# A change to a kernel

A Trainium2 kernel in raw Bass. Each change is traced through the code before it is run; then its result is given, and at the end why.

## The kernel

This version passes the check below. Parts that the changes do not touch are left out, as marked.

~~~python
import concourse.bass as bass
from concourse import mybir
from contextlib import ExitStack
fp32 = mybir.dt.float32
fp32r = mybir.dt.float32r
bf16 = mybir.dt.bfloat16
int32 = mybir.dt.int32
ALU = mybir.AluOpType
ACT = mybir.ActivationFunctionType
AX = mybir.AxisListType
P = 128
PASSES = ((0, 0), (0, 1), (1, 0))
def wait(eng, sem, value):
    if not (isinstance(value, int) and value <= 0):
        eng.wait_ge(sem, value)
def xattn_moe_kernel(nc, x, ctx, taps, skip, gate_w, w_gate, w_up, w_down, sw_gate, sw_up, sw_down, out):
    B, ROWS, L = x.shape
    H = taps.shape[0]
    HD = ROWS // H
    E, _, I = w_gate.shape
    IS = sw_gate.shape[1]
    CAP, TOPK, EPS = 256, 4, 1e-5
    T = B * ROWS
    LB = L // P
    GH = 4
    GR = GH * HD
    NG = H // GH
    TR = P // B
    TT = GR // TR
# ... lines 30 to 34 left out
    SJ = -(-IS // P)
    SK = [min(P, IS - j * P) for j in range(SJ)]
    ORDER = [SJ - 1] + list(range(SJ - 1))
    REST = SK[-1]
    UP = IS + E
# ... lines 40 to 56 left out
    with es:
        def sem(name):
            return es.enter_context(nc.semaphore(name))
        arena_bytes = (nc.sbuf_bytes_remaining - 256) // 32 * 32
        arena = es.enter_context(nc.sbuf_tensor("arena", [P, arena_bytes // 4], fp32))
        arena_base = nc.sbuf_base - arena_bytes
        cursor = [arena_base]
        def place(name, shape, dt):
            size = 1
            for n in shape[1:]:
                size *= n
            size = -(-size * (2 if dt == bf16 else 4) // 32) * 32
            t = nc.alloc_sbuf_tensor_at(name, shape, dt, offset=cursor[0])
            cursor[0] += size
            assert cursor[0] <= arena_base + arena_bytes, (name, cursor[0])
            return t
        ident = place("ident", [P, P], fp32)
        same_b = place("same_b", [P, P], bf16)
        before_in_b = place("before_in_b", [P, P], bf16)
        earlier_b = place("earlier_b", [P, P], bf16)
        later_row = place("later_row", [P, P], bf16)
        col_i = place("col_i", [P, P], int32)
        colmod_i = place("colmod_i", [P, P], int32)
        row_i = place("row_i", [P, 3], int32)
        row_f = place("row_f", [P, 3], fp32)
        iota_c = place("iota_c", [P, P], bf16)
        tok_i = place("tok_i", [P, TE], int32)
        carrier = place("carrier", [P, 3], fp32)
        carrier_d = place("carrier_d", [P, 2], fp32)
        half_neg = place("half_neg", [P, TT], fp32)
        logits = place("logits", [P, NG, TT * E], fp32)
        lgT = place("lgT", [P, GT], fp32)
        xstat = place("xstat", [P, TT, 6], fp32)
        xmv = place("xmv", [P, TT, 2], fp32)
        xve = place("xve", [P, TT], fp32)
        xrs = place("xrs", [P, TT], fp32)
        xnm = place("xnm", [P, TT], fp32)
        xnb = place("xnb", [P, TT], fp32)
        tstat = place("tstat", [P, TT, 6], fp32)
        tmv = place("tmv", [P, TT, 2], fp32)
        tve = place("tve", [P, TT], fp32)
        trs = place("trs", [P, TT], fp32)
        tnm = place("tnm", [P, TT], fp32)
        tnb = place("tnb", [P, TT], fp32)
        shared_at = cursor[0]
        sw = place("sw", [P, LB, 2, UP + IS], fp32r)
        sd = place("sd", [P, SJ, 2, L], fp32r)
        xT = place("xT", [P, LB, 2, GT], fp32r)
        sil = place("sil", [P, 2, CAP], fp32)
        mid = place("mid", [P, 2, CAP], fp32)
        stage_at = cursor[0]
        midh = place("midh", [P, SJ, CAP], fp32r)
        midl = place("midl", [P, SJ, CAP], fp32r)
        ffn_end = cursor[0]
        cursor[0] = stage_at
        sw_raw = place("sw_raw", [P, 2, 2 * IS], fp32)
        cursor[0] = ffn_end
        yo = place("yo", [P, TT, L], fp32)
        x1 = place("x1", [P, 2, TT, L], fp32)
        xn = place("xn", [P, TT, L], fp32)
        zone = cursor[0]
        x_t = place("x_t", [P, 3, TT, L], fp32)
        spare_at = cursor[0] - TT * L * 4
        c_t = place("c_t", [P, TT, L], fp32)
        xq = place("xq", [P, TT, L], fp32)
        kT = place("kT", [P, 2, LB, GR * B], fp32)
        spare_end = cursor[0] - LB * GR * B * 4
        qT = place("qT", [P, 2, LB, GR * B], fp32)
        kv = place("kv", [P, 2, LB, PW], fp32)
        kv_more = []
        kvh_at = cursor[0]
        kvh = place("kvh", [P, 2, LB, PW], fp32r)
        kvl = place("kvl", [P, 2, LB, PW], fp32r)
        kvl_end = cursor[0]
        for n in range(2):
            cursor[0] = kvh_at + (2 * n + 1) * LB * PW * 4
            kv_more.append(place(f"kv_more{n}", [P, LB, PW], fp32))
        assert cursor[0] == kvl_end
        toep = [place(f"toep{n}", [P, 2, L], fp32r) for n in range(2)]
        oT = place("oT", [P, LB, GR * B], fp32)
        prod_at = cursor[0]
        prod = place("prod", [P, 2, LB, HD * B // 2, HD, 2], fp32)
        cursor[0] = prod_at
        tap_rows = place("tap_rows", [H, L], fp32)
        pad = place("pad", [H, TW], fp32)
        padhl = place("padhl", [H, 2, TW], fp32r)
        skip_t = place("skip_t", [H, 1], fp32)
        gate_rows = place("gate_rows", [E, L], fp32)
        PADW = E + 8
        cursor[0] = spare_at
        scp = place("scp", [P, NT, PADW], fp32)
        rep = place("rep", [P, NT, PADW], fp32)
        top8 = place("top8", [P, NT, 8], fp32)
        r_max = place("r_max", [P, NT], fp32)
        r_sum = place("r_sum", [P, NT], fp32)
        r_rec = place("r_rec", [P, NT], fp32)
        chosen = place("chosen", [P, TE], fp32)
        reset = place("reset", [P, TE], fp32)
        wt = place("wt", [P, TE], fp32)
        wtmp = place("wtmp", [P, TE], fp32)
        wrest = place("wrest", [P, TE], fp32)
        V = place("V", [P, TE, 6], bf16)
        run = place("run", [P, TE], fp32)
        excl_b = place("excl_b", [P, TE], bf16)
        tot_b = place("tot_b", [P, TE], bf16)
        chosen_b = place("chosen_b", [P, TE], bf16)
        assert cursor[0] <= spare_end
        cursor[0] = zone
        VH = place("VH", [P, TE, HALVES, 6], bf16)
        in_half = place("in_half", [P, HALVES, TE], bf16)
        assert cursor[0] <= spare_at
        cursor[0] = spare_end
        ew0 = place("ew0", [P, LB, 2, 2 * I], fp32r)
        ed0 = place("ed0", [P, EJ, 2, L], fp32r)
        raw_w0 = place("raw_w0", [P, LB, 2 * I], fp32)
        raw_d0 = place("raw_d0", [P, EJ, L], fp32)
        xg = [place(f"xg{k}", [P, HALVES, L], fp32) for k in range(2)]
        onehot = place("onehot", [P, NT, P], bf16)
        rank = place("rank", [P, TE], fp32)
        rank_in = place("rank_in", [P, TE], fp32)
        slot_f = place("slot_f", [P, HALVES, 6], fp32)
        slot_a = place("slot_a", [P, HALVES], fp32)
        slot_b = place("slot_b", [P, HALVES], fp32)
        slot_rows = place("slot_rows", [P, E, HALVES], int32)
        slot_wts = place("slot_wts", [P, E, HALVES], fp32)
        cursor[0] = shared_at
        raw_w = [raw_w0, place("raw_w1", [P, LB, 2 * I], fp32)]
        raw_d = [raw_d0, place("raw_d1", [P, EJ, L], fp32)]
        ew = [ew0, place("ew1", [P, LB, 2, 2 * I], fp32r)]
        assert cursor[0] <= shared_at + LB * 2 * (UP + IS) * 4
        ed = [ed0, place("ed1", [P, EJ, 2, L], fp32r)]
        xgT = [xT, place("xgT1", [P, LB, 2, CAP], fp32r)]
        def raw_down(piece):
            return x1[:, 1, :, :] if piece == LB + 1 else yo[:]
        yb = es.enter_context(nc.psum_tensor("yb", [P, LB, 512], fp32))
        gu = es.enter_context(nc.psum_tensor("gu", [P, 2, 512], fp32))
        mb = es.enter_context(nc.psum_tensor("mb", [P, 2, 512], fp32))
# ... lines 194 to 210 left out
        gate_t, gate_h, gate_l = sem("gate_t"), sem("gate_h"), sem("gate_l")
# ... lines 212 to 215 left out
        c_tr, q_tr = sem("c_tr"), sem("q_tr")
        k_ev, q_ev = sem("k_ev"), sem("q_ev")
        kv0_m = sem("kv0_m")
        kv_m, kv_l = sem("kv_m"), sem("kv_l")
# ... lines 220 to 252 left out
        def raw_shared(piece):
            if piece == 2:
                return x1[:].rearrange("p a t l -> p (a t l)")[:, 0:2 * IS]
            return sw_raw[:, piece % 2 if piece < 2 else 0, :]
        def whole(n):
            return isinstance(n, int) and n < GH
# ... lines 259 to 262 left out
        def by_halves(n):
            return isinstance(n, int) and n < GH
# ... lines 265 to 271 left out
        def _(sp):
# ... lines 273 to 288 left out
            def load_shared(piece):
                if piece < LB:
                    rows = slice(piece * P, (piece + 1) * P)
                    sp.dma_start(raw_shared(piece)[:, 0:IS], sw_gate[rows, :]).then_inc(swraw_in[piece], 16)
                    sp.dma_start(raw_shared(piece)[:, IS:2 * IS], sw_up[rows, :]).then_inc(swraw_in[piece], 16)
                else:
                    for h in range(2):
# ... lines 296 to 298 left out
                        if j == SJ - 1:
                            sp.dma_start(raw_down(piece)[REST:2 * REST, h, :], sw_down[j * P:IS, :])\
# ... lines 301 to 305 left out
            def steps(g, heads, post, chunk, ahead):
                for hl in range(GH):
                    if heads:
                        n = GH * g + hl
                        if not (isinstance(n, int) and n + 2 >= H):
                            sp.wait_ge(conv, n + 1)
                            load_toep(n + 2, hl % 2)
                    if hl == 0 and post:
                        store(xn_g, xn, g - 1, t_nrm, xn_out, TT * (g - 1))
                    if hl == 0 and chunk:
                        store(out_g, yo, g - 2, dn_ok, out_out, TT * (g - 2))
                    if hl == 1 and ahead:
                        wait(sp, x1_ok, TT * g)
                        wait(sp, c_tr, TT * (g + 2))
# ... lines 320 to 328 left out
            sp.wait_ge(c_tr, TT)
# ... lines 330 to 346 left out
            sp.wait_ge(c_tr, TT * 2)
# ... lines 348 to 361 left out
            sp.wait_ge(c_tr, TT * 3)
# ... lines 363 to 406 left out
        def _(pe):
# ... lines 408 to 411 left out
            def convolve(n, hl, between=None):
                s = hl % 2
                if whole(n):
                    if n == 0:
                        pe.wait_ge(kv0_m, 2)
                    else:
                        pe.wait_ge(kv_m, n)
                    pe.wait_ge(first_in[n], 16)
                else:
                    pe.wait_ge(kv_h, n + 1 - GH)
                    pe.wait_ge(kv_l, n + 1 - GH)
                    pe.wait_ge(toep_in[s], 16 * ((n - GH - s) // 2 + 1) if isinstance(n, int)
                               else n * 8 - (8 * GH - 16 + 8 * s))
                wait(pe, d_half if by_halves(n) else d_mul, n)
                for lb in range(LB):
                    if by_halves(n) and lb == LB // 2:
                        last.then_inc(conv_half, 1)
                        if between:
                            between(0)
                        wait(pe, d_mul, n)
                    if whole(n):
                        for m in range(lb + 1):
                            d = (LB - 1 - lb + m) * P
                            last = pe.matmul(yb[:, lb, 0:PW], toep[s][:, n // 2, d:d + P].bitcast(fp32),
                                             whole_kv(n)[:, m, :], start=(m == 0), stop=(m == lb))
                        continue
                    steps = [(m, a, b) for m in range(lb + 1) for a, b in PASSES]
                    for i, (m, a, b) in enumerate(steps):
                        d = (LB - 1 - lb + m) * P
                        rhs = (kvh, kvl)[b]
                        last = pe.matmul(yb[:, lb, 0:PW], toep[s][:, a, d:d + P], rhs[:, s, m, :],
                                         start=(i == 0), stop=(i == len(steps) - 1))
                last.then_inc(conv, 1)
            def prep_ctx(g):
                pe.wait_ge(ctx_in, 32 * g + 32)
                wait(pe, n_l, TT * (g - 1))
                for t in range(TT):
                    wait(pe, q_ev, TT * (g - 1) + t + 1)
                    transposes(mb[:, t, :], lambda c: c_t[:, t, c * P:(c + 1) * P]).then_inc(c_tr, 1)
            def prep_q(g):
                wait(pe, lg_ok, g - 1)
                for t in range(TT):
                    pe.wait_ge(x_nrm, TT * g + t + 1)
                    pe.wait_ge(k_ev, TT * g + t + 1)
                    transposes(mb[:, t, :], lambda c: xq[:, t, (LB - 1 - c) * P:(LB - c) * P]).then_inc(q_tr, 1)
            def mixed_out(g, nq):
                pe.wait_ge(d_sum, GH * (g + 1))
                for t in range(TT):
                    wait(pe, q_ev, TT * nq + t + 1)
                    last = transposes(mb[:, t, :], lambda c: oT[:, LB - 1 - c, t * P:(t + 1) * P])
                    last.then_inc(o_tr, 1)
            def normalised(g):
                for t in range(TT):
                    pe.wait_ge(t_nrm, TT * g + t + 1)
                    pe.wait_ge(x1_ok, TT * g + t + 1)
                    transposes(mb[:, t, :], lambda c: xn[:, t, c * P:(c + 1) * P]).then_inc(n_tr, 1)
            def router_waits(g):
                pe.wait_ge(lgT_ok, g + 1)
                pe.wait_ge(n_l, TT * g + TT)
                if not isinstance(g, int) or g < NG - 1:
                    pe.wait_ge(k_ev, TT * g + TT * 2)
            def router(g):
                at = SK[-1]
                for t in range(TT):
                    last = pe.transpose(mb[:, 1, t * E:(t + 1) * E], lgT[at:at + E, t * P:(t + 1) * P],
                                        ident[at:at + E, at:at + E])
                last.then_inc(lg_tr, 1)
            def gate_up(g, i):
                j = ORDER[i]
                if isinstance(g, int) and g == 0 and i == 0:
# ... lines 482 to 492 left out
                for u in range(2):
                    m = SK[j] + (E if j == SJ - 1 and u == 0 else 0)
                    for c in range(LB):
                        for a, b in PASSES:
                            col = u * UP + j * P
                            last = pe.matmul(gu[0:m, i % 2, u * GT:(u + 1) * GT], sw[:, c, a, col:col + m],
# ... lines 499 to 501 left out
            def down(g, tiles=range(TT), chunks=range(-1, SJ - 1)):
                last_chunk = isinstance(g, int) and g == NG - 1
                if isinstance(g, int) and g == 0:
# ... lines 505 to 513 left out
                    if -1 in chunks:
                        pe.matmul(gu[:, t, :], midh[0:2 * REST, SJ - 1, cols], sd[0:2 * REST, SJ - 1, 0, :],
                                  start=True, stop=False)
                        pe.matmul(gu[:, t, :], midh[0:2 * REST, SJ - 1, cols], sd[0:2 * REST, SJ - 1, 1, :],
                                  start=False, stop=False)
                    for j in chunks:
                        if j < 0:
                            continue
                        if last_chunk and t == 0 and j == SJ - 2:
                            pe.wait_ge(mid_h, SJ * g + SJ)
                            pe.wait_ge(last_l, 2)
                        for a, b in PASSES:
                            last = pe.matmul(gu[:, t, :], (midh, midl)[a][:, j, cols], sd[:, j, b, :],
                                             start=False, stop=(j == SJ - 2 and (a, b) == PASSES[-1]))
                    if SJ - 2 in chunks:
                        last.then_inc(dn_mm, 1)
            def steps(g, prep, post, chunk):
                convolve(GH * g, 0)
                if post:
                    mixed_out(g - 1, g)
                if chunk:
                    down(g - 2)
                if post and chunk:
                    normalised(g - 1)
                convolve(GH * g + 1, 1)
                if post and not chunk:
                    normalised(g - 1)
                if prep:
                    prep_ctx(g + 1)
                if post:
                    gate_up(g - 1, 0)
                    gate_up(g - 1, 1)
                convolve(GH * g + 2, 2)
                if post:
                    router_waits(g - 1)
                    gate_up(g - 1, 2)
                    router(g - 1)
                    gate_up(g - 1, 3)
                if prep:
                    prep_q(g + 1)
                convolve(GH * g + 3, 3)
                if post:
                    gate_up(g - 1, 4)
                    gate_up(g - 1, 5)
# ... lines 558 to 574 stand in the diff
            with pe.Fori(3, NG - 1) as g:
                steps(g, True, True, True)
            steps(NG - 1, False, True, True)
            mixed_out(NG - 1, NG - 1)
            down(NG - 2, [0])
            down(NG - 2, [1], range(-1, 2))
            normalised(NG - 1)
            down(NG - 2, [1], range(2, SJ - 1))
            gate_up(NG - 1, 0)
            router_waits(NG - 1)
            router(NG - 1)
            for i in range(1, 3):
                gate_up(NG - 1, i)
            pe.wait_ge(rt_c, 1)
            for lhs, rhs in ((before_in_b, chosen_b), (same_b, excl_b), (earlier_b, tot_b)):
                last = pe.matmul(yb[:, 0, 0:TE], lhs[:], rhs[:], start=(lhs is before_in_b),
                                 stop=(lhs is earlier_b))
            last.then_inc(rt_mm, 1)
            gate_up(NG - 1, 3)
            gate_up(NG - 1, 4)
            def slots(e):
                pe.wait_ge(oh_ok, e + 1)
                wait(pe, sl_cp, e)
                for t in range(NT):
                    col = e * NT + t
                    last = pe.matmul(yb[:, 2, 0:HALVES * 6], onehot[:, t, :],
                                     VH[:, bass.ds(col, 1), :, :].rearrange("p a h c -> p (a h c)"),
                                     start=(t == 0), stop=(t == NT - 1))
                last.then_inc(sl_mm, 1)
            def rows_t(e, k):
                pe.wait_ge(rows_in[k], 16 * HALVES * ((e - k) // 2) + 16 * HALVES if isinstance(e, int)
                           else e * (8 * HALVES) + (16 - 8 * k) * HALVES)
                for h in range(HALVES):
                    wait(pe, g_l, HALVES * e - HALVES + h + 1)
                    transposes(yb[:, h, :], lambda c: xg[k][:, h, c * P:(c + 1) * P]).then_inc(g_tr, 1)
            def expert_gu(e, k, j):
                m = EK[j]
                if j == 0:
                    pe.wait_ge(ew_h, LB * e + LB)
                    pe.wait_ge(ew_l, LB * e + LB)
                    pe.wait_ge(g_h, HALVES * e + HALVES)
                    pe.wait_ge(g_l, HALVES * e + HALVES)
                if isinstance(e, int) and e == 0 and j < TT:
                    pe.wait_ge(dn_ok, TT * (NG - 1) + j + 1)
# ... lines 619 to 627 left out
            def expert_down(e, k):
# ... lines 629 to 632 left out
                for h in range(HALVES):
                    wait(pe, e_ok, HALVES * e - HALVES + h + 1)
                    for j in range(EJ):
                        for a, b in PASSES:
                            lhs = (midh, midl)[a]
                            last = pe.matmul(mb[:, h, :], lhs[0:EK[j], EJ * k + j, h * P:(h + 1) * P],
# ... lines 639 to 641 left out
            def last_down(e, k):
                pe.wait_ge(ed_h, e + 1)
                pe.wait_ge(ed_l, e + 1)
                for j in range(EJ):
                    pe.wait_ge(e_midh, EJ * e + j + 1)
                    pe.wait_ge(e_midl, EJ * e + j + 1)
                    for h in range(HALVES):
                        if j == 0:
                            pe.wait_ge(e_ok, HALVES * e - HALVES + h + 1)
                        for a, b in PASSES:
                            lhs = (midh, midl)[a]
                            last = pe.matmul(mb[:, h, :], lhs[0:EK[j], EJ * k + j, h * P:(h + 1) * P],
# ... lines 654 to 685 left out
        def _(act):
            def split_shared(piece):
                if piece < LB:
                    act.wait_ge(swraw_in[piece], 32)
                    raw = raw_shared(piece)
                    act.activation(sw[:, piece, 0, 0:IS], raw[:, 0:IS], ACT.Copy)
                    act.activation(sw[:, piece, 0, UP:UP + IS], raw[:, IS:2 * IS], ACT.Copy).then_inc(sw_h, 1)
# ... lines 693 to 715 left out
            def evacuate(dst, g, arrived, signal, free, free_at):
                for t in range(TT):
                    act.wait_ge(arrived, TT * g + t + 1)
                    wait(act, free, free_at)
                    tile = dst[:, bass.ds(g % 2, 1), :, t * P:(t + 1) * P].rearrange("p s c w -> p (s c) w")
                    act.activation(tile, mb[:, t, :].rearrange("p (c w) -> p c w", c=LB), ACT.Copy).then_inc(signal, 1)
            def round_kv(n, s):
                act.wait_ge(kv_m, n)
                if isinstance(n, int) and n == GH + 1:
# ... lines 725 to 742 left out
            def round_tokens(g):
                for t in range(TT):
                    act.wait_ge(n_tr, TT * g + t + 1)
                    wait(act, gu_mm, SJ * g)
                    act.activation(xT[:, :, 0, t * P:(t + 1) * P], mb[:, t, :].rearrange("p (c k) -> p c k", c=LB),
                                   ACT.Copy).then_inc(n_h, 1)
            def keep_scores(g):
                act.wait_ge(lg_tr, g + 1)
                act.activation(logits[:, bass.ds(g, 1), :].rearrange("p a e -> p (a e)"), mb[:, 1, 0:TT * E],
# ... lines 752 to 756 left out
            def steps(g, prep, post, extra=()):
                for piece in extra[0:1]:
                    split_shared(piece)
                early = isinstance(g, int) and g == 1
# ... lines 761 to 765 left out
                if early:
                    round_kv(GH * g + 2, 0)
                if not prep:
                    exponents(0)
                for piece in extra[1:2]:
                    split_shared(piece)
                if not early:
                    round_kv(GH * g + 3, 1)
                if prep:
                    evacuate(kT, g + 1, c_tr, k_ev, kv_m, GH * g - 1)
                if post:
                    for i in range(2):
                        silu(g - 1, i)
                        round_mid(g - 1, i)
                if early:
                    round_kv(GH * g + 3, 1)
                if prep and not early:
                    round_kv(GH * g + 4, 0)
                if prep:
                    norm_q(g + 1)
                if post:
                    keep_scores(g - 1)
                for piece in extra[2:3]:
                    if piece:
                        split_shared(piece)
                if post:
                    for i in range(2, 4):
                        silu(g - 1, i)
                        round_mid(g - 1, i)
                        if early and i == 2:
                            round_kv(GH * g + 4, 0)
                if prep:
                    evacuate(qT, g + 1, q_tr, q_ev, d_mul, GH * g)
                    round_kv(GH * g + 5, 1)
                for piece in extra[3:4]:
                    split_shared(piece)
                if post:
                    for i in range(4, 6):
                        silu(g - 1, i)
                        round_mid(g - 1, i)
            act.dma_start(tap_rows[:], taps).then_inc(taps_in, 16)
            act.dma_start(skip_t[:], skip.rearrange("(h a) -> h a", a=1)).then_inc(taps_in, 16)
            act.wait_ge(pad_whole, 1)
            act.dma_start(first_dram, pad[0:GH, :]).then_inc(first_out, 16)
# ... lines 810 to 822 stand in the diff
            evacuate(qT, 1, q_tr, q_ev, d_mul, 0)
            round_kv(GH + 1, 1)
            steps(1, True, True, (4, 5, None, 6))
            steps(2, True, True)
            with act.Fori(3, NG - 1) as g:
                steps(g, True, True)
            steps(NG - 1, False, True)
            norm_tokens(NG - 1)
            round_tokens(NG - 1)
            silu(NG - 1, 0)
            keep_scores(NG - 1)
            exponents(1)
            def split_w(e, k, c):
                act.wait_ge(raw_in[k], 32 * ((e - k) // 2) + 32 if isinstance(e, int) else e * 16 + (32 - 16 * k))
                wait(act, e_mm, EJ * e - EJ)
                act.activation(ew[k][:, c, 0, :], raw_w[k][:, c, :], ACT.Copy).then_inc(ew_h, 1)
            def split_d(e, k):
                act.wait_ge(rawd_in[k], 32 * ((e - k) // 2) + 32 if isinstance(e, int) else e * 16 + (32 - 16 * k))
                wait(act, e_dn, HALVES * e - HALVES)
                act.activation(ed[k][:, 0:2, 0, :], raw_d[k][:, 0:2, :], ACT.Copy)
                act.activation(ed[k][0:EK[2], 2, 0, :], raw_d[k][0:EK[2], 2, :], ACT.Copy).then_inc(ed_h, 1)
            def weigh(e, k):
                if isinstance(e, int) and e == 0:
                    act.wait_ge(out_out, 16 * TT * NG)
                    act.wait_ge(xn_out, 16 * TT * NG)
                act.wait_ge(sl_ok, e + 1)
                for h in range(HALVES):
                    act.wait_ge(e_dn, HALVES * e + h + 1)
                    wait(act, added, 16 * HALVES * (e - 1))
                    act.activation(weighed[k][:, h, :], mb[:, h, :], ACT.Copy, scale=slot_wts[:, e, h:h + 1]).then_inc(e_ok, 1)
            def round_rows(e, k):
                for h in range(HALVES):
                    act.wait_ge(g_tr, HALVES * e + h + 1)
                    wait(act, e_mm, EJ * e - EJ)
                    act.activation(xgT[k][:, :, 0, h * P:(h + 1) * P],
                                   yb[:, h, :].rearrange("p (c n) -> p c n", c=LB), ACT.Copy).then_inc(g_h, 1)
            def e_silu(e, k, j):
                m, s = EK[j], (EJ * k + j) % 2
                act.wait_ge(e_mm, EJ * e + j + 1)
                wait(act, e_mid, EJ * e + j - 1)
                act.activation(sil[0:m, s, :], egu[j][0:m, 0:CAP], ACT.Silu).then_inc(e_sil, 1)
            def e_round(e, k, j):
                m, s = EK[j], (EJ * k + j) % 2
                act.wait_ge(e_mid, EJ * e + j + 1)
# ... lines 867 to 909 left out
        def _(pool):
# ... lines 911 to 937 left out
            def pairs(n, g, hl):
                s = hl % 2
                pool.wait_ge(k_ev, TT * g + TT)
                if isinstance(n, int) and GH <= n < GH + 2:
                    pool.wait_ge(conv, n - GH + 1)
                elif not whole(n):
                    pool.wait_ge(kv_h, n - 1 - GH)
                    pool.wait_ge(kv_l, n - 1 - GH)
                to = whole_kv(n) if whole(n) else kv[:, s, :, :]
                src = kT[:, bass.ds(g % 2, 1), :, hl * HD * B:(hl + 1) * HD * B].rearrange("p s c w -> p (s c) w")
                for d in range(HD):
                    w = (HD - d) * B
                    last = pool.tensor_tensor(to[:, :, POFF[d]:POFF[d] + w], src[:, :, 0:w],
                                              src[:, :, d * B:HD * B], ALU.mult)
                last.then_inc(kv_m, 1)
            def low_kv(n, s):
                pool.wait_ge(kv_h, n + 1 - GH)
                if isinstance(n, int) and n == GH + 1:
# ... lines 956 to 958 left out
                pool.wait_ge(kv_m, n)
                pool.tensor_tensor(kvl[:, s, :, :], kv[:, s, :, :], kvh[:, s, :, :].bitcast(fp32), ALU.subtract)\
                    .then_inc(kv_l, 1)
            def low_mid(g, i):
# ... lines 963 to 965 left out
                wait(pool, dn_mm, TT * g)
                pool.tensor_tensor(midl[0:m, j, :], mid[0:m, i % 2, :], midh[0:m, j, :].bitcast(fp32), ALU.subtract)\
                    .then_inc(mid_l, 1)
            def split_shared(piece):
                pool.wait_ge(sw_h, piece + 1)
                for to, at in ((0, 0), (UP, IS)):
                    last = pool.tensor_tensor(sw[:, piece, 1, to:to + IS], raw_shared(piece)[:, at:at + IS],
                                              sw[:, piece, 0, to:to + IS].bitcast(fp32), ALU.subtract)
                last.then_inc(sw_lp, 1)
            def steps(g, prep, post, chunk):
                if chunk:
                    low_mid(g - 2, 4)
                    low_mid(g - 2, 5)
                if post and not chunk:
                    inverse_t(g - 1)
                    split_shared(3)
                pairs(GH * g + 2, g, 2)
                if post and chunk:
                    inverse_t(g - 1)
                low_kv(GH * g + 2, 0)
                pairs(GH * g + 3, g, 3)
                low_kv(GH * g + 3, 1)
                if prep and not (post and not chunk):
                    pairs(GH * g + 4, g + 1, 0)
                if post:
                    low_mid(g - 1, 1)
                if prep:
                    inverse_x(g + 1)
                    if post and not chunk:
                        pairs(GH * g + 4, g + 1, 0)
                    low_kv(GH * g + 4, 0)
                    pairs(GH * g + 5, g + 1, 1)
                if post:
                    low_mid(g - 1, 2)
                    low_mid(g - 1, 3)
                if prep:
                    low_kv(GH * g + 5, 1)
            pool.wait_ge(k_ev, TT)
            for d in range(3, HD):
                w = (HD - d) * B
                last = pool.tensor_tensor(kv[:, 0, :, POFF[d]:POFF[d] + w], kT[:, 0, :, 0:w],
                                          kT[:, 0, :, d * B:HD * B], ALU.mult)
            last.then_inc(kv0_m, 1)
            inverse_x(0)
# ... lines 1010 to 1019 stand in the diff
            steps(1, True, True, False)
            steps(2, True, True, True)
            with pool.Fori(3, NG - 1) as g:
                steps(g, True, True, True)
            steps(NG - 1, False, True, True)
            low_mid(NG - 2, 4)
            low_mid(NG - 2, 5)
            inverse_t(NG - 1)
            parts = [0]
            def weights(i):
                tiles = ROUND[i]
                w, left = by_tile(wt, tiles), by_tile(wrest, tiles)
                part = lambda c: V[:, :, c:c + 1].rearrange("p (e n) a -> p n (e a)", n=NT)[:, tiles, :]
                def step(ins):
                    parts[0] += 1
                    ins.then_inc(rt_step, 1)
                    pool.wait_ge(rt_step, parts[0])
                pool.wait_ge(rt_go, i + 1)
                step(pool.tensor_tensor(w, scp[:, tiles, 0:E],
                                        r_rec[:, tiles].unsqueeze(2).broadcast_to([P, width(tiles), E]), ALU.mult))
                step(pool.tensor_copy(part(3), w))
                step(pool.tensor_tensor(left, w, part(3), ALU.subtract))
                step(pool.tensor_copy(part(4), left))
                step(pool.tensor_tensor(w, left, part(4), ALU.subtract))
                pool.tensor_copy(part(5), w).then_inc(rt_w, 1)
            weights(0)
            pool.wait_ge(conv, H)
            pool.wait_ge(d_sum, H)
            pool.wait_ge(o_tr, TT * NG)
            pool.wait_ge(n_l, TT * NG)
            for k in range(2):
                pool.memset(xg[k][:], 0.0).then_inc(xg_zero, 1)
            pool.wait_ge(xg_zero, 2)
            def gather(e, k):
                pool.wait_ge(sl_ok, e + 1)
                wait(pool, g_tr, HALVES * e - HALVES)
                wait(pool, carried[0], e)
                pool.memset(carrier[:, 0:1], 0.0).then_inc(carried[0], 1)
                for h in range(HALVES):
                    pool.indirect_dma_start(xg[k][:, h, :], None, xn_dram,
                                            bass.IndirectOffsetOnAxis(slot_rows[:, e, h:h + 1], 0),
                                            bounds_check=T - 1, oob_is_err=False).then_inc(rows_in[k], 16)
            def scatter(e, k):
                wait(pool, added, 16 * HALVES * e)
                if isinstance(e, int) and e == 0:
# ... lines 1065 to 1091 left out
        def _(dve):
# ... lines 1093 to 1097 left out
            def split_shared(piece):
                dve.wait_ge(sw_h, piece + 1)
                if piece < LB:
                    for to, at in ((0, 0), (UP, IS)):
                        last = dve.tensor_tensor(sw[:, piece, 1, to:to + IS], raw_shared(piece)[:, at:at + IS],
                                                 sw[:, piece, 0, to:to + IS].bitcast(fp32), ALU.subtract)
                    last.then_inc(sw_l, 1)
                else:
                    for h in range(2):
                        j = 2 * (piece - LB) + h
                        m = SK[j] if j < SJ - 1 else 2 * REST
                        last = dve.tensor_tensor(sd[0:m, j, 1, :], raw_down(piece)[0:m, h, :],
                                                 sd[0:m, j, 0, :].bitcast(fp32), ALU.subtract)
# ... lines 1111 to 1130 left out
            def multiply(n, g, hl):
                s = hl % 2
                dve.wait_ge(conv_half if by_halves(n) else conv, n + 1)
                dve.wait_ge(q_ev, TT * g + TT)
                wait(dve, d_sum, n - 1)
                q = qT[:, bass.ds(g % 2, 1), :, hl * HD * B:(hl + 1) * HD * B].rearrange("p s c w -> p (s c) w")
# ... lines 1137 to 1152 left out
            def add_up(n, g, hl):
                s = hl % 2
                dve.wait_ge(d_mul, n + 1)
                wait(dve, o_tr, TT * g)
                dve.tensor_reduce(oT[:, :, hl * HD * B:(hl + 1) * HD * B].rearrange("p c (a u) -> p c a u", u=2),
                                  prod[:, s, :, :, :, :].rearrange("p c a i u -> p c a u i"), AX.X, ALU.add)\
                    .then_inc(d_sum, 1)
            def add_x(g):
                if isinstance(g, int) and g == 0:
                    low_done(dve, 2)
                for t in range(TT):
                    dve.wait_ge(o_tr, TT * g + t + 1)
                    wait(dve, dn_ok, TT * (g - 1))
                    dve.tensor_tensor(x1_tile(g, t), mb[:, t, ::-1], x_tile(g, t), ALU.add).then_inc(x1_ok, 1)
# ... lines 1167 to 1170 left out
            def low_tokens(g):
                for t in range(TT):
# ... lines 1173 to 1175 left out
                    dve.tensor_tensor(xT[:, :, 1, cols], mb[:, t, :].rearrange("p (c n) -> p c n", c=LB),
                                      xT[:, :, 0, cols].bitcast(fp32), ALU.subtract).then_inc(n_l, 1)
# ... lines 1178 to 1186 left out
            def low_rest(g):
                dve.wait_ge(mid_h, SJ * g + 1)
                wait(dve, dn_mm, TT * g)
                dve.tensor_tensor(midh[REST:2 * REST, SJ - 1, :], mid[0:REST, 0, :],
                                  midh[0:REST, SJ - 1, :].bitcast(fp32), ALU.subtract).then_inc(rest_l, 1)
            def low_mid(g, i):
# ... lines 1193 to 1195 left out
                dve.tensor_tensor(midl[:, j, :], mid[:, i % 2, :], midh[:, j, :].bitcast(fp32), ALU.subtract)\
# ... lines 1197 to 1202 left out
            def scores(i):
# ... lines 1204 to 1207 left out
                dve.tensor_tensor(rep[:, tiles, 0:E], src,
                                  r_max[:, tiles].unsqueeze(2).broadcast_to([P, width(tiles), E]),
                                  ALU.subtract).then_inc(rt, 1)
            def start_round_one():
                dve.wait_ge(c_tr, TT * NG)
                dve.wait_ge(q_tr, TT * NG)
                dve.wait_ge(kv_m, GH * (NG - 1) - 1)
# ... lines 1215 to 1240 left out
                for t in range(tiles.start, tiles.stop):
                    last = dve.match_replace(rep[:, t, :], top8[:, t, :], scp[:, t, :], -2.0)
                dve.reciprocal(r_rec[:, tiles], r_sum[:, tiles]).then_inc(rt_go, 1)
                dve.wait_ge(rt_go, i + 1)
            def choose(i):
                tiles = ROUND[i]
                link(dve.tensor_tensor(by_tile(chosen, tiles), rep[:, tiles, 0:E], scp[:, tiles, 0:E],
                                       ALU.not_equal))
            def ranks():
                link(dve.memset(reset[:].rearrange("p (e n) -> p e n", n=NT)[:, :, 0:1], 0.0))
                dve.tensor_copy(chosen_b[:], chosen[:])
                link(dve.tensor_tensor_scan(run[:], reset[:], chosen[:], 0.0, ALU.mult, ALU.add))
                dve.tensor_tensor(excl_b[:], run[:], chosen[:], ALU.subtract)
                dve.tensor_copy(tot_b[:].rearrange("p (e n) -> p e n", n=NT),
                                run[:].rearrange("p (e n) -> p e n", n=NT)[:, :, NT - 1:NT]
                                .broadcast_to([P, E, NT])).then_inc(rt_c, 1)
            def places():
                dve.wait_ge(rt_mm, 1)
                link(dve.scalar_tensor_tensor(out=rank[:], in0=yb[:, 0, 0:TE], scalar=1.0, in1=chosen[:],
                                              op0=ALU.add, op1=ALU.mult))
                link(dve.tensor_scalar(rank[:], rank[:], -1.0, None, ALU.add))
                link(dve.tensor_scalar(wtmp[:], rank[:], float(P), None, ALU.is_ge))
                dve.scalar_tensor_tensor(out=rank_in[:], in0=wtmp[:], scalar=-float(P), in1=rank[:],
                                         op0=ALU.mult, op1=ALU.add)
                dve.scalar_tensor_tensor(out=in_half[:, 0, :], in0=rank[:], scalar=0.0, in1=wtmp[:],
                                         op0=ALU.is_ge, op1=ALU.subtract)
                link(dve.scalar_tensor_tensor(out=in_half[:, 1, :], in0=rank[:], scalar=float(CAP), in1=wtmp[:],
                                              op0=ALU.is_lt, op1=ALU.mult))
            def values(first, last):
                cols = slice(first * NT, last * NT)
                for h in range(HALVES):
                    end = dve.tensor_tensor(VH[:, cols, h, :], V[:, cols, :],
                                            in_half[:, h, cols].unsqueeze(2)
                                            .broadcast_to([P, cols.stop - cols.start, 6]), ALU.mult)
                link(end)
            def steps(g, prep, post, chunk, extra=()):
                if chunk:
                    add_x(g - 1)
                if not prep:
                    start_round_one()
                multiply(GH * g, g, 0)
                if post and not chunk:
                    add_x(g - 1)
                if chunk:
                    chunk_sum(g - 2, [0])
# ... lines 1286 to 1295 stand in the diff
                    if piece:
                        split_shared(piece)
                for hl in range(1, GH):
                    multiply(GH * g + hl, g, hl)
# ... lines 1300 to 1305 stand in the diff
                        middle(g - 1, 2 * hl - 1)
                    if prep and hl == 1:
                        prep_stats(g + 1)
                    for piece in extra[hl:hl + 1]:
                        if piece:
                            split_shared(piece)
                    if not prep and hl == 1:
                        softmax(0)
                        find(0)
                        slot_columns()
            dve.memset(carrier_d[:], 0.0)
            dve.wait_ge(taps_in, 32)
            dve.wait_ge(pad_ok, 1)
            link(dve.tensor_copy(pad[:, 0:L], tap_rows[:, ::-1]))
            dve.tensor_tensor(pad[:, L - 1:L], pad[:, L - 1:L], skip_t[:], ALU.add).then_inc(pad_whole, 1)
            dve.wait_ge(pad_whole, 1)
            link(dve.tensor_copy(padhl[:, 0, :], pad[:]))
            dve.tensor_tensor(padhl[:, 1, :], pad[:], padhl[:, 0, :].bitcast(fp32), ALU.subtract).then_inc(taps_hl, 1)
            prep_stats(0)
            dve.wait_ge(k_ev, TT)
            for d in range(3):
                w = (HD - d) * B
                last = dve.tensor_tensor(kv[:, 0, :, POFF[d]:POFF[d] + w], kT[:, 0, :, 0:w],
                                         kT[:, 0, :, d * B:HD * B], ALU.mult)
            last.then_inc(kv0_m, 1)
            dve.wait_ge(consts, N_CONST)
            dve.tensor_scalar(row_i[:, 1:2], row_i[:, 0:1], B - 1, None, ALU.bitwise_and)
            link(dve.tensor_scalar(row_i[:, 2:3], row_i[:, 0:1], B.bit_length() - 1, None, ALU.logical_shift_right))
            link(dve.tensor_copy(row_f[:], row_i[:]))
            dve.tensor_scalar(later_row[:], col_i[:], row_f[:, 0:1], None, ALU.is_gt)
            dve.tensor_scalar(earlier_b[:], colmod_i[:], row_f[:, 1:2], None, ALU.is_gt)
            link(dve.tensor_scalar(same_b[:], colmod_i[:], row_f[:, 1:2], None, ALU.is_equal))
            link(dve.tensor_tensor(before_in_b[:], same_b[:], later_row[:], ALU.mult))
            dve.wait_ge(first_out, 16)
            dve.wait_ge(taps_out, 16)
            steps(0, True, False, False)
            split_shared(2)
            steps(1, True, True, False, (4, 5, None, 6))
            steps(2, True, True, True)
            with dve.Fori(3, NG - 1) as g:
                steps(g, True, True, True)
            steps(NG - 1, False, True, True)
            add_x(NG - 1)
            top(0)
# ... lines 1350 to 1374 left out
            def low_w(e, k, c):
                dve.wait_ge(ew_h, LB * e + c + 1)
                wait(dve, e_mm, EJ * e - EJ)
                dve.tensor_tensor(ew[k][:, c, 1, :], raw_w[k][:, c, :], ew[k][:, c, 0, :].bitcast(fp32),
                                  ALU.subtract).then_inc(ew_l, 1)
            def low_rows(e, k):
                for h in range(HALVES):
# ... lines 1382 to 1384 left out
                    dve.tensor_tensor(xgT[k][:, :, 1, cols], yb[:, h, :].rearrange("p (c n) -> p c n", c=LB),
                                      xgT[k][:, :, 0, cols].bitcast(fp32), ALU.subtract).then_inc(g_l, 1)
# ... lines 1387 to 1393 left out
            def e_low(e, k, j):
# ... lines 1395 to 1397 left out
                dve.tensor_tensor(midl[0:m, EJ * k + j, :], mid[0:m, s, :],
                                   midh[0:m, EJ * k + j, :].bitcast(fp32), ALU.subtract).then_inc(e_midl, 1)
            def low_d(e, k):
                dve.wait_ge(ed_h, e + 1)
                wait(dve, e_dn, HALVES * e - HALVES)
                dve.tensor_tensor(ed[k][:, 0:2, 1, :], raw_d[k][:, 0:2, :], ed[k][:, 0:2, 0, :].bitcast(fp32),
                                   ALU.subtract)
                dve.tensor_tensor(ed[k][0:EK[2], 2, 1, :], raw_d[k][0:EK[2], 2, :],
                                   ed[k][0:EK[2], 2, 0, :].bitcast(fp32), ALU.subtract).then_inc(ed_l, 1)
            def unit(e, k, before, next2):
# ... lines 1408 to 1425 left out
                if isinstance(e, int) and e == 0:
# ... lines 1427 to 1489 left out
~~~

## The check

Each version is built for the chip and then run in the instruction-level simulator with its race detector on. The run must end, and the outputs must be finite and agree with the reference within bounds. A version can fail by a data race, a semaphore race, a deadlock, NaN or inf, wrong values, a read of memory that it has not written, or a refusal by the build. The simulator fills memory that was never written with NaN and refuses most reads of bytes that still belong to an earlier tile.

## Change 1, to the kernel above

~~~diff
--- before.py
+++ after.py
@@ -558,17 +558,17 @@
             pe.wait_ge(consts, 2)
             prep_ctx(0)
             convolve(0, 0, prep_q)
+            prep_ctx(1)
+            convolve(1, 1)
             pe.wait_ge(gate_in, 16)
-            pe.wait_ge(q_ev, TT)
+            pe.wait_ge(k_ev, 2 * TT)
             for c in range(LB):
                 last = pe.transpose(mb[:, 0, c * E:(c + 1) * E], gate_rows[:, c * P:(c + 1) * P], ident[0:E, 0:E])
             last.then_inc(gate_t, 1)
-            convolve(1, 1)
+            convolve(2, 2)
+            convolve(3, 3)
             pe.wait_ge(gate_h, 1)
             pe.wait_ge(gate_l, 1)
-            prep_ctx(1)
-            convolve(2, 2)
-            convolve(3, 3)
             prep_q(1)
             steps(1, True, True, False)
             steps(2, True, True, True)
@@ -810,13 +810,13 @@
             evacuate(kT, 0, c_tr, k_ev, c_tr, 0)
             norm_q(0)
             evacuate(qT, 0, q_tr, q_ev, q_tr, 0)
+            evacuate(kT, 1, c_tr, k_ev, kv_m, 0)
             split_shared(0)
             act.wait_ge(gate_t, 1)
             act.activation(sw[:, :, 0, IS:UP], mb[:, 0, 0:LB * E].rearrange("p (c e) -> p c e", c=LB),
                            ACT.Copy).then_inc(gate_h, 1)
             split_shared(1)
             split_shared(2)
-            evacuate(kT, 1, c_tr, k_ev, kv_m, 0)
             norm_q(1)
             round_kv(GH, 0)
             split_shared(3)
@@ -1010,10 +1010,10 @@
             pairs(1, 0, 1)
             pairs(2, 0, 2)
             pairs(3, 0, 3)
+            pairs(GH, 1, 0)
+            pairs(GH + 1, 1, 1)
             split_shared(0)
-            pairs(GH, 1, 0)
             inverse_x(1)
-            pairs(GH + 1, 1, 1)
             low_kv(GH, 0)
             low_kv(GH + 1, 1)
             split_shared(1)
@@ -1286,10 +1286,6 @@
                 add_up(GH * g, g, 0)
                 if chunk:
                     chunk_sum(g - 2, [1])
-                if isinstance(g, int) and g == 0:
-                    dve.wait_ge(gate_h, 1)
-                    dve.tensor_tensor(sw[:, :, 1, IS:UP], mb[:, 0, 0:LB * E].rearrange("p (c e) -> p c e", c=LB),
-                                      sw[:, :, 0, IS:UP].bitcast(fp32), ALU.subtract).then_inc(gate_l, 1)
                 if post:
                     low_tokens(g - 1)
                 for piece in extra[0:1]:
@@ -1300,6 +1296,10 @@
                     if post:
                         middle(g - 1, 2 * hl - 2)
                     add_up(GH * g + hl, g, hl)
+                    if isinstance(g, int) and g == 0 and hl == 2:
+                        dve.wait_ge(gate_h, 1)
+                        dve.tensor_tensor(sw[:, :, 1, IS:UP], mb[:, 0, 0:LB * E].rearrange("p (c e) -> p c e", c=LB),
+                                          sw[:, :, 0, IS:UP].bitcast(fp32), ALU.subtract).then_inc(gate_l, 1)
                     if post and hl == 1:
                         low_rest(g - 1)
                     if post:
~~~

### Trace

1. Hunks.
- PE prologue: `prep_ctx(1)` and `convolve(1, 1)` move ahead of the gate transpose into `mb[:, 0]`. Its wait `q_ev >= TT` becomes `k_ev >= 2*TT`. `convolve(2)` and `convolve(3)` move ahead of the `gate_h`/`gate_l` waits.
- ACT: `evacuate(kT, 1, ...)` moves ahead of `split_shared(0)` and the gate copy.
- Pool: `pairs(GH, 1, 0)` and `pairs(GH+1, 1, 1)` move ahead of `split_shared(0)` and `inverse_x(1)`.
- DVE: the `gate_l` subtraction moves from after `add_up(0)` to after `add_up(2)`.

2. TT. `mb` is `[P, 2, 512]` and is indexed by `t`, and `down(NG-2, [0])`, `[1]` name two tiles, so TT = 2.

3. `prep_ctx(1)` overwriting `mb`. Does it land on q transposes that ACT has not read? For g=1, `wait(pe, q_ev, TT*(g-1)+t+1)` gives 1 for t=0 and 2 for t=1. These are the increments of `evacuate(qT, 0)`, each on the activation that reads `mb[:, t]`. The `n_l` wait is 0 and is skipped. `ctx_in >= 64` needs the second ctx load, which SP issues after `sp.wait_ge(c_tr, TT)`. The lines around that wait are left out.

4. Early `evacuate(kT, 1)`. It waits for `c_tr` 3 and then 4, from `prep_ctx(1)`, and writes slot `kT[:, 1]`. That is the slot's first use, so the skipped `kv_m` wait (0) drops nothing. To reach `prep_ctx(1)`, PE must finish issuing `convolve(0)`, which needs `kv0_m >= 2`, `first_in[0]` and, in `prep_q(0)`, `x_nrm` and `k_ev`. All of these come from ACT work placed before this evacuate, or from Pool and DVE work that needs only `k_ev >= 2`. No cycle forms.

5. Gate transpose. `k_ev >= 4` fires on completion of the last read of bank `mb[:, 1]`. Values 3 and 4 come from one engine, so the t=0 read is counted as well. The dropped `q_ev >= TT` wait is already made inside `prep_ctx(1)`, earlier on PE. Ahead of the transpose, `convolve(1)` waits for `kv_m >= 1`, `d_half >= 1` and `d_mul >= 1`. These come from Pool `pairs(1)` and DVE `multiply(0)`, neither of which depends on `gate_t`.

6. Readers of the transposed gate weights. ACT waits for `gate_t >= 1`, and DVE waits for `gate_h >= 1`, so the two reads of bank `mb[:, 0]` cannot collide. The next PE write is `prep_q(1)`, behind `gate_h` and `gate_l`. `convolve(2)` and `convolve(3)` write only `yb`.

7. Can DVE reach `gate_l` when PE waits for it after `convolve(3)`?
- `convolve(2)` needs `kv_m >= 2` and `d_mul >= 2` from `multiply(1)`, which needs `conv_half >= 2`.
- `convolve(3)` needs `kv_m >= 3` and `d_mul >= 3` from `multiply(2)`, issued before `add_up(2)` and the gate block.
- DVE then waits for `gate_h`, which ACT gives after `gate_t` and `split_shared(0)`, the latter waiting only for `swraw_in[0]`. Where SP issues that load is left out.
- `prep_stats(1)` at hl=1 now precedes the gate block. Its body is left out; ACT's `norm_q(1)` still comes after the gate copy.

The printed waits form a chain without a loop.

8. Pool `pairs(4)` and `pairs(5)`. Both wait for `k_ev >= 4`, which no longer sits behind `split_shared(2)` on ACT. They also wait for `conv >= 1` and `conv >= 2`. Both `convolve(0)` and `convolve(1)` complete without Pool's `split_shared(0)`. `pairs(4)` writes `kv[:, 0]`, which `convolve(0)` reads as the `kv0_m` product, and `conv >= 1` closes that. `pairs(5)` writes `kv[:, 1]` behind `conv >= 2`. The body of `whole_kv` is left out, but two `kv_more` buffers fit heads 2 and 3. `kv_m` still counts 1, 2, 3, 4, 5 in the same order.

9. Delayed Pool `split_shared(0)`. ACT's later `split_shared` pieces may depend on it through SP reloading `sw_raw[:, 0]` for piece 3. Pool reaches it after `conv >= 2`, which step 8 shows needs nothing from those pieces. `inverse_x(1)` follows and feeds `norm_q(1)`, then `x_nrm`, then `prep_q(1)`, all later. `low_kv(GH, 0)` waits for `kv_m >= 4` and `kv_h >= 1`, unchanged.

10. Aliasing. `gate_rows` is placed inside `prod`, after `tap_rows`, `pad`, `padhl` and `skip_t`: `cursor[0] = prod_at`. Does DVE overwrite it before the later transpose reads it?
- Before the change, PE transposed right after `convolve(0)`. `multiply(1)`, which writes slot `prod[:, 1]`, waited for `conv_half >= 2`, incremented by a matmul after the transposes. The Trainium skill (PSUM) states that matmuls complete in program order, so slot 1 was protected.
- After the change, `conv_half = 2` fires inside `convolve(1)`, ahead of the transposes. Before its first writes `multiply(1)` waits only on `conv_half >= 2`, `q_ev >= 2` and `d_sum >= 0`, so these writes are unordered with PE's read of `gate_rows`.
- `convolve(1)` also waits for `d_mul >= 1`, so slot 0 is fully written before the read.
- Sizes: `transposes` fills 512 columns, so L = 512 and LB = 4. `gate_rows` starts at 2048 + 12·TW bytes plus 32. Toeplitz windows reach `d + P = L`, so TW is near 2L, giving about 14 KiB, ending about 16 KiB.
- A slot is LB·HD·B·HD·4 bytes. With PW = B·HD(HD+1)/2 ≤ 512 and TT = GH·HD·B/P = 2, HD·B = 64. HD = 8 gives an 8 KiB slot, and `gate_rows` lies in slot 1 on partitions 0 to E-1.
- HD is not printed. A larger HD puts it in slot 0, which is overwritten outright.

11. Forecast. Steps 3 to 9 close. Step 10 does not: `multiply(1)` writes `prod[:, 1]` over `gate_rows` with no semaphore tying it to PE's gate transpose. The expected first failure is a data race on SBUF; wrong router weights would follow only later.

Verdict before the run: it fails with a data race (chance of passing: 7 in 100).

### Result

The version failed with a data race.

~~~text
RaceCondition: Single-core race (core 0)
WRITE(prod_101) without proper synchronization with prior op READ(gate_rows_106) which is PE instruction #45, but this WRITE is only synchronized with PE instructions through #37.
Prior Instruction I-525 :  PE Matmult wait:S[k_ev]>=4 out=[dt.float32@mb_set:[[1024, 128], [1, 16]]] in=[dt.float32@ident_49_set:[[128, 16], [1, 16]], dt.float32@gate_rows_106_set:[[512, 16], [1, 128]]] start_tensor_calc=True stop_tensor_calc=True is_transpose=True tile_size=(32, 128) tile_position=(0, 0) 
Current Instruction I-6904 : DVE TensorTensor wait:S[q_ev]>=2 out=[dt.float32@prod_101_set+2048:[[4096, 128], [16, 64], [1, 2]]] in=[dt.float32@yb_set:[[2048, 128], [512, 2], [1, 64]], dt.float32@qT_92_set+64:[[2048, 128], [256, 2], [1, 64]]] op=AluOpType.mult 
~~~

## Trying a fix

Step 10 found this: the DVE write is `multiply(1)` into `prod[:, 1]` (offset 2048), released by PE #37; the `gate_rows` transpose is #45. `convolve(1, 1)` ahead of the transposes set it off. They must precede `convolve(1)`'s `conv_half`; restoring that order needs no semaphore.

~~~diff
--- before.py
+++ after.py
@@ -560,5 +560,4 @@
             convolve(0, 0, prep_q)
             prep_ctx(1)
-            convolve(1, 1)
             pe.wait_ge(gate_in, 16)
             pe.wait_ge(k_ev, 2 * TT)
@@ -566,4 +565,5 @@
                 last = pe.transpose(mb[:, 0, c * E:(c + 1) * E], gate_rows[:, c * P:(c + 1) * P], ident[0:E, 0:E])
             last.then_inc(gate_t, 1)
+            convolve(1, 1)
             convolve(2, 2)
             convolve(3, 3)
~~~

The second `conv_half` increment again follows every read of `gate_rows`, so `multiply(1)` is ordered. `k_ev >= 2 * TT` now stands before `convolve(1)`, but `evacuate(kT, 1, ...)` needs only `prep_ctx(1)`, so no cycle forms. No count or space changes. The early context pass, evacuation and pairs stay, as does the later DVE subtraction. The main remaining risk is a second fault in left-out lines of SP or the buffer reuse. Chance of passing: 88 in 100.

The patched version passed the check.

The patched version passed, so the run confirms the restored order and the absence of a cycle; it was not run on a chip. The patch cures the fault, giving up the gate transposes' place behind `convolve(1)`, which now follows the `k_ev` wait. "They must precede" is too strong: a DVE wait on `gate_t` before `multiply(1)` would order them too. The claim that no cycle forms also rests on the `ctx_in` load that `prep_ctx(1)` waits for, whose SP lines are left out.

## Why change 1 failed

The rule: a write through one name for shared bytes must be ordered after the last read, through the other name, of the data it replaces. Between two engines that takes a wait, or a chain of waits, on an increment that fires only once the read has completed. The Trainium skill (PSUM) states that matmuls complete in program order. In the passing kernel `conv_half` from `convolve(1)` therefore covered the earlier gate reads.

A chip would be exposed too (not run). The Trainium skill (Trainium Architecture) calls unsynchronised access by independent engines a real hazard, and here products could replace gate weights on partitions 0 to 15.

The trace in hindsight. Step 10 decided it.

One figure in step 10 is false: "TW is near 2L, giving about 14 KiB, ending about 16 KiB". The reported write ends at byte 12232 of `prod` and meets the first chunk of `gate_rows`. The start, at least 2080 + 12·TW, is therefore below 12232, so TW is at most 845. TW is not printed, and that figure was a guess.

The message settles HD = 8 (the write's stride of 16 elements is 2·HD), the 8 KiB slot, L = 512 and TT = 2 (`k_ev>=4`). The larger HD that step 10 left open therefore does not arise. Step 4 counts `first_in[0]` among ACT, Pool and DVE work, but no printed line increments it. It also says that the Pool and DVE work needs only `k_ev >= 2`, which is false: before its `kv0_m` products DVE also waits for `taps_in` and `pad_ok`. Steps 3, 4, 7, 8 and 9 rested on left-out lines; the patched version keeps their order, except that `convolve(1)` now follows the gate transposes, and it ends.

To carry over. When a change delays the read of a buffer that is placed over another buffer's bytes, or brings forward the signal that releases a writer, list the writers under the other name. Check that each write that replaces the data is still ordered after the read, by waits or an explicit drain.
